# A change to a kernel

A Trainium2 kernel in raw Bass. Each change is traced through the code before it is run; then its result is given, and at the end why.

## The reference

~~~python
import numpy as np
import jax
import jax.numpy as jnp
def _softmax(x, axis=-1):
    return jax.nn.softmax(x, axis=axis)
def _gelu(x):
    return jax.nn.gelu(x, approximate=True)
def _silu(x):
    return jax.nn.silu(x)
def _sigmoid(x):
    return jax.nn.sigmoid(x)
def _layernorm(x, axis=-1, eps=1e-5):
    m = jnp.mean(x, axis=axis, keepdims=True)
    v = jnp.var(x, axis=axis, keepdims=True)
    return (x - m) / jnp.sqrt(v + eps)
def _scatter_add(tgt, idx, src, axis=0):
    return tgt.at[idx].add(src)
def _segment_sum(src, seg, n):
    return jax.ops.segment_sum(src, seg, n)
kernel_name = 'mk_adj_preln_d1_adj_256_915fe2'
def setup_inputs(seed: int = 0):
    np.random.seed(seed)
    _w = jnp.asarray
    def _rec_inputs():
        import jax
        import jax.numpy as jnp
        _gk = jax.random.key(seed)
        x = -0.0005207 + 1.001 * jax.random.normal(jax.random.fold_in(_gk, 1), (8192, 256), jnp.float32)
        _w = (1.0 + jnp.arange(8192, dtype=jnp.float32)) ** -0.5
        _w = _w / _w.mean()
        _pij = jnp.clip(0.00195312 * _w[:, None] * _w[None, :], 0.0, 1.0)
        _a = jax.random.uniform(jax.random.fold_in(_gk, 2), (8192, 8192)) < _pij
        adj = _a.astype(jnp.int32)
        return x, adj
    x, adj = _rec_inputs()
    def _L0_gnn_setup():
        import jax, jax.numpy as jnp
        import numpy as np
        N, D = (8192, 256)
        NEG_BIG = -9000000000000000.0
        key = jax.random.key(seed)
        k1, k2, k3 = jax.random.split(key, 3)
        h = jax.random.normal(k1, (N, D), dtype=jnp.float32)
        adj = jax.random.randint(k2, (N, N), 0, 2, dtype=jnp.int32)
        bound = np.sqrt(6.0 / (2 * D + 1)).astype(np.float32)
        a = jax.random.uniform(k3, (2 * D, 1), dtype=jnp.float32, minval=-bound, maxval=bound)
        return {'h': h, 'adj': adj, 'a': a}
    _L0_gnn_all = _L0_gnn_setup()
    _L0_gnn_in = {k: v for k, v in _L0_gnn_all.items() if k in ('a', )}
    del _L0_gnn_all
    return {
        "x": x,
        "adj": adj,
        "L0_gnn_a": _L0_gnn_in["a"],
    }
def reference(x, adj, L0_gnn_a):
    import jax
    import jax.numpy as jnp
    def _L0_gnn_ref(h, adj, a):
        import jax, jax.numpy as jnp
        import numpy as np
        N, D = (8192, 256)
        NEG_BIG = -9000000000000000.0
        d = h.shape[1]
        h1 = h @ a[:d]
        h2 = h @ a[d:]
        e = jax.nn.leaky_relu(h1 + h2.T, negative_slope=0.01)
        attention = jnp.where(adj > 0, e, NEG_BIG)
        attention = jax.nn.softmax(attention, axis=1)
        return attention @ h
    h = jnp.maximum(_layernorm(x, axis=-1), 0.0)
    x = x + _L0_gnn_ref(h, adj, L0_gnn_a)
    return x
_drawn_inputs = setup_inputs
def setup_inputs(seed=0):
    import zlib
    import numpy as np
    out = dict(_drawn_inputs(seed))
    spreads = {}
    factors = {}
    for name, (base, spread) in spreads.items():
        noise = np.random.default_rng([zlib.crc32(name.encode()), seed]).standard_normal(out[name].shape)
        drawn = base * np.exp(spread * noise) if base else spread * noise
        out[name] = jnp.asarray(drawn.astype(out[name].dtype))
    for name, factor in factors.items():
        out[name] = (out[name] * factor).astype(out[name].dtype)
    return out
~~~

## The kernel

This version passes the check below.

~~~python
import concourse.bass as bass
from concourse import mybir
from contextlib import ExitStack
def masked_graph_attention(nc, x, adj, a, out):
    f32, f32r, i32, i8 = mybir.dt.float32, mybir.dt.float32r, mybir.dt.int32, mybir.dt.int8
    f8 = mybir.dt.float8e5
    ALU = mybir.AluOpType
    ACT = mybir.ActivationFunctionType
    ds = bass.ds
    P = 128
    N, D = x.shape
    G = 4
    BLK = P * G
    NB = N // BLK
    NI = NB // 2
    NT = N // P
    CI, PI = 2, 4
    CB, PB = CI * NI, PI * NI
    NTOT = NB * NI
    PAIR = 2 * BLK
    WC = D + 2
    HL, LL = 4, 2
    PS = 128
    EPS = 1e-5
    SLOPE = 0.01
    HEADROOM = 35.0
    x_v = x.rearrange("(c p e) d -> c p (e d)", p=P, e=G)
    out_v = out.rearrange("(c p e) d -> c p (e d)", p=P, e=G)
    adj_v = adj.rearrange("(b p t) j -> b p t j", p=P, t=G)
    a_row = a.rearrange("k o -> o k")
    ctx = ExitStack()
    with ctx:
        def sb(name, shape, dt):
            return ctx.enter_context(nc.sbuf_tensor(name, shape, dt))
        def pb(name, shape, dt):
            return ctx.enter_context(nc.psum_tensor(name, shape, dt))
        def sem(name):
            return ctx.enter_context(nc.semaphore(name))
        h_hi = sb("h_hi", [P, NT, WC], f32r)
        h_lo = sb("h_lo", [P, NT, WC], f32r)
        adj_in = sb("adj_in", [P, CI, G, BLK], i32)
        mask8 = sb("mask8", [P, CI, G, BLK], f8)
        mask_words = mask8[:, :, :, :].rearrange("p c t j -> p (c t j)").bitcast(f32).rearrange(
            "p (c t w) -> p c t w", c=CI, t=G)
        E = sb("E", [P, PAIR], f32)
        W = sb("W", [P, 2, PAIR], f32)
        w_hi = sb("w_hi", [P, HL, PAIR], f32r)
        w_lo = sb("w_lo", [P, LL, PAIR], f32r)
        r_rep = sb("r_rep", [P, 2, BLK], f32)
        rb = sb("rb", [P, G, P], f32)
        ident = sb("ident", [P, P], f32)
        ones = sb("ones", [P, P], f32)
        a_rep = sb("a_rep", [P, 2 * D], f32)
        xb = sb("xb", [P, G, D], f32)
        hb = sb("hb", [P, G, D], f32)
        hsum = hb[:, 0, :]
        stage = sb("stage", [P, G, WC], f32)
        hacc = stage[:, :, 0:D]
        r_all = sb("r_all", [P, NT], f32)
        q_all = sb("q_all", [P, NT], f32)
        bst = sb("bst", [P, G, 6], f32)
        mv = sb("mv", [P, G, 2], f32)
        rstd = sb("rstd", [P, G], f32)
        mhalf = sb("mhalf", [P, G], f32)
        h12 = sb("h12", [P, 2, G], f32)
        anorm = sb("anorm", [P, 2], f32)
        nshift = sb("nshift", [P, 2], f32)
        nsum = sb("nsum", [P, 1], f32)
        floor = sb("floor", [P, 1], f32)
        eps = sb("eps", [P, G], f32)
        d_now = sb("d_now", [P, G], f32)
        half = sb("half", [P, 2], f32)
        zrow = sb("zrow", [P, G], f32)
        den = sb("den", [P, G], f32)
        rinv = sb("rinv", [P, G], f32)
        acc = pb("acc", [P, G, 512], f32)
        T = pb("T", [P, CI, BLK], f32)
        T8 = T[:, :, :].rearrange("p c w -> p (c w)").bitcast(i8).rearrange("p (c i e) -> p c e i", c=CI, e=G)
        rep = pb("rep", [P, BLK], f32)
        hs_ps = pb("hs_ps", [P, 512], f32)
        junk = hs_ps[:, :].rearrange("p (u d) -> p u d", u=2)
        s_a = sem("a_loaded")
        s_adj = [sem(f"adj_loaded{i}") for i in range(CI)]
        s_x = sem("x_loaded")
        s_const = sem("constants_ready")
        s_pool = sem("pool_step")
        s_mask = sem("mask_ready")
        s_gate = sem("convert_gate")
        s_vgate = sem("aggregate_gate")
        s_T = sem("mask_transposed")
        s_e = sem("e_ready")
        s_w = sem("w_ready")
        s_hi = sem("hi_ready")
        s_lo = sem("lo_ready")
        s_lop = sem("lo_pool_ready")
        s_used = sem("pair_used")
        s_acc = sem("acc_done")
        s_free = sem("acc_evacuated")
        s_den = sem("den_step")
        s_rinv = sem("rinv_ready")
        s_fin = sem("finish_step")
        s_o = sem("out_ready")
        s_stored = sem("out_stored")
        s_rb = sem("rb_ready")
        s_rep = sem("rep_ready")
        s_rr = sem("r_rep_ready")
        s_bn = sem("bn_done")
        s_st = sem("stats_ready")
        s_rs = sem("rstd_ready")
        s_z = sem("normed")
        s_h = sem("h_ready")
        s_dot = sem("row_sums_done")
        s_ex = sem("exps_ready")
        s_hacc = sem("hacc_done")
        s_g = sem("scaled_ready")
        s_hh = sem("h_hi_ready")
        s_hl = sem("h_lo_ready")
        s_ns = sem("nshift_ready")
        s_fl = sem("floor_ready")
        s_hp = sem("hsum_psum_ready")
        s_hs = sem("hsum_ready")
        block = ctx.enter_context(nc.Block())
        def run(eng, iteration):
            def one(b, first_block, last_block):
                iteration(b, 0, first_block, last_block, True, False)
                with eng.Fori(1, NI - 1) as it:
                    iteration(b, it, first_block, last_block, False, False)
                iteration(b, NI - 1, first_block, last_block, False, True)
            one(0, True, False)
            with eng.Fori(1, NB - 1) as b:
                one(b, False, False)
            one(NB - 1, False, True)
        @block.sync
        def _(sp):
            def load_x(c):
                sp.dma_start(xb[:, :, :].rearrange("p e d -> p (e d)"), x_v[c]).then_inc(s_x, 16)
            def load_adj(b, it, kc, wait):
                n = b * NI + it
                if wait:
                    sp.wait_ge(s_mask, n * CI + kc - 1)
                sp.dma_start(adj_in[:, kc, :, :], adj_v[b, :, :, ds((it * CI + kc) * BLK, BLK)]).then_inc(
                    s_adj[kc], 16)
            def residual(b):
                if not isinstance(b, int) or b > 0:
                    sp.wait_ge(s_stored, 16 * b)
                else:
                    sp.wait_ge(s_z, NB)
                sp.dma_start(xb[:, :, :].rearrange("p e d -> p (e d)"), x_v[b]).then_inc(s_x, 16)
            def store(b):
                sp.wait_ge(s_o, b + 1)
                sp.dma_start(out_v[b], xb[:, :, :].rearrange("p e d -> p (e d)")).then_inc(s_stored, 16)
            def iteration(b, it, first_block, last_block, first, last):
                for kc in range(CI):
                    if first_block:
                        c = it * CI + kc
                        if not (first and kc == 0):
                            sp.wait_ge(s_z, c)
                        load_x(c)
                        if first and kc == 0:
                            sp.dma_start(a_rep[:, :], a_row.partition_broadcast(P)).then_inc(s_a, 16)
                    load_adj(b, it, kc, not (first_block and first))
                if first and not first_block:
                    residual(b - 1)
                if last and not first_block:
                    store(b - 1)
            run(sp, iteration)
            residual(NB - 1)
            store(NB - 1)
            sp.wait_ge(s_stored, 16 * NB)
        @block.gpsimd
        def _(pool):
            nc.gpsimd.memset(ident[:], 0.0).then_inc(s_pool, 1)
            nc.gpsimd.memset(ones[:], 1.0)
            nc.gpsimd.memset(mhalf[:], -0.5)
            nc.gpsimd.memset(half[:], 0.5)
            nc.gpsimd.memset(eps[:], EPS)
            nc.gpsimd.memset(hacc, 0.0)
            nc.gpsimd.memset(h_hi[:, :, D + 1:WC].bitcast(f32), 0.0)
            nc.gpsimd.memset(h_lo[:, :, D + 1:WC].bitcast(f32), 0.0)
            pool.wait_ge(s_pool, 1)
            nc.gpsimd.affine_select(out=ident[:], in_=ident[:], compare_op=ALU.not_equal, fill=1.0, base=0,
                                    pattern=[[-1, P]], channel_multiplier=1).then_inc(s_const, 1)
            pool.wait_ge(s_const, 1)
            pool.wait_ge(s_dot, 2)
            nc.gpsimd.tensor_tensor(nshift[:], anorm[:], half[:], ALU.pow).then_inc(s_pool, 1)
            pool.wait_ge(s_pool, 2)
            nc.gpsimd.tensor_scalar(anorm[:], nshift[:], -(1.0 - SLOPE) * float(D) ** 0.5, HEADROOM,
                                    ALU.mult, ALU.add).then_inc(s_pool, 1)
            pool.wait_ge(s_pool, 3)
            nc.gpsimd.tensor_scalar(nshift[:], anorm[:], 0.0, None, ALU.min).then_inc(s_pool, 1)
            pool.wait_ge(s_pool, 4)
            nc.gpsimd.tensor_tensor(nsum[:], nshift[:, 0:1], nshift[:, 1:2], ALU.add).then_inc(s_ns, 1)
            def norm(c):
                pool.wait_ge(s_st, c + 1)
                if not isinstance(c, int) or c > 0:
                    pool.wait_ge(s_z, c)
                nc.gpsimd.tensor_tensor(rstd[:], mv[:, :, 1], eps[:], ALU.add).then_inc(s_pool, 1)
                pool.wait_ge(s_pool, 5 + c)
                nc.gpsimd.tensor_tensor(rstd[:], rstd[:], mhalf[:], ALU.pow).then_inc(s_rs, 1)
            def scale(c):
                pool.wait_ge(s_h, c + 1)
                nc.gpsimd.tensor_tensor(hacc, hacc, hb[:, :, :], ALU.add).then_inc(s_hacc, 1)
                pool.wait_ge(s_ex, c + 1)
                pool.wait_ge(s_hacc, c + 1)
                nc.gpsimd.tensor_tensor(hb[:, :, :], hb[:, :, :], d_now[:].unsqueeze(2).to_broadcast([P, G, D]),
                                        ALU.mult).then_inc(s_g, 1)
            def spread_r(b):
                if isinstance(b, int) and b == 0:
                    pool.wait_ge(s_ex, 1)
                else:
                    pool.wait_ge(s_rep, b)
                pool.wait_ge(s_const, 1)
                nc.gpsimd.tensor_copy(rb[:, :, :], r_all[:, ds(G * b, G)].unsqueeze(2).to_broadcast([P, G, P])
                                      ).then_inc(s_rb, 1)
            def subtract(g, k, early):
                pool.wait_ge(s_hi, g + 1)
                if not early:
                    pool.wait_ge(s_used, g + 1 - LL)
                nc.gpsimd.tensor_tensor(w_lo[:, k % LL, PAIR - PS:PAIR], W[:, k % 2, PAIR - PS:PAIR],
                                        w_hi[:, k % HL, PAIR - PS:PAIR].bitcast(f32), ALU.subtract).then_inc(s_lop, 1)
            def finish(b):
                pool.wait_ge(s_rinv, b + 1)
                pool.wait_ge(s_x, 16 * (NB + b + 1))
                if isinstance(b, int) and b == 0:
                    pool.wait_ge(s_hs, 1)
                for t in range(G):
                    u = stage[:, t, 0:D]
                    nc.gpsimd.tensor_tensor(hb[:, 1, :], hsum, zrow[:, t:t + 1].to_broadcast([P, D]), ALU.mult).then_inc(s_fin, 1)
                    pool.wait_ge(s_fin, 3 * (G * b + t) + 1)
                    nc.gpsimd.tensor_tensor(u, u, hb[:, 1, :], ALU.add).then_inc(s_fin, 1)
                    pool.wait_ge(s_fin, 3 * (G * b + t) + 2)
                    nc.gpsimd.tensor_tensor(hb[:, 2, :], u, rinv[:, t:t + 1].to_broadcast([P, D]), ALU.mult).then_inc(s_fin, 1)
                    pool.wait_ge(s_fin, 3 * (G * b + t) + 3)
                    last = nc.gpsimd.tensor_tensor(xb[:, t, :], xb[:, t, :], hb[:, 2, :], ALU.add)
                last.then_inc(s_o, 1)
            def iteration(b, it, first_block, last_block, first, last):
                n = b * NI + it
                if first and not last_block and first_block:
                    norm(0)
                    scale(0)
                    spread_r(0)
                    norm(1)
                    scale(1)
                if last and not last_block:
                    spread_r(b + 1)
                for k in range(PI):
                    if first_block and not last:
                        c = it * CI + k // 2 + 2
                        if k % 2 == 0:
                            norm(c)
                        else:
                            scale(c)
                    subtract(n * PI + k, k, first_block and first and k < LL)
                if first and not first_block:
                    finish(b - 1)
            run(pool, iteration)
            finish(NB - 1)
        @block.scalar
        def _(act):
            act.wait_ge(s_ns, 1)
            nc.scalar.activation(floor[:], nsum[:], ACT.Exp).then_inc(s_fl, 1)
            def relu(c):
                act.wait_ge(s_dot, 2 * G * (c + 1) + 2)
                hf = hb[:, :, :].rearrange("p e d -> p (e d)")
                nc.scalar.activation(hf, hf, ACT.Relu).then_inc(s_h, 1)
            def exps(c):
                k = ds(G * c, G)
                act.wait_ge(s_dot, 2 * G * (c + 1) + 2)
                nc.scalar.activation(r_all[:, k], h12[:, 0, :], ACT.Exp, bias=nshift[:, 0:1], scale=1.0 - SLOPE)
                nc.scalar.activation(q_all[:, k], h12[:, 1, :], ACT.Exp, bias=nshift[:, 1:2], scale=1.0 - SLOPE)
                nc.scalar.activation(d_now[:], h12[:, 1, :], ACT.Exp, scale=SLOPE).then_inc(s_ex, 1)
            def round_h(c):
                act.wait_ge(s_g, c + 1)
                act.wait_ge(s_ex, c + 1)
                nc.scalar.activation(h_hi[:, ds(G * c, G), 0:D], hb[:, :, :], ACT.Copy)
                nc.scalar.activation(h_hi[:, ds(G * c, G), D], d_now[:], ACT.Copy).then_inc(s_hh, 1)
            def convert(n, kc, wait):
                act.wait_ge(s_adj[kc], 16 * (n + 1))
                if wait:
                    act.wait_ge(s_T, n * CI + kc - 1)
                act.sem_inc(s_gate, 1)
                nc.scalar.activation(mask8[:, kc, :, :].rearrange("p t j -> p (t j)"),
                                     adj_in[:, kc, :, :].rearrange("p t j -> p (t j)"),
                                     ACT.Copy, bias=-0.5, scale=1.0, saturate=False).then_inc(s_mask, 1)
            def round_w(g, k, wait):
                act.wait_ge(s_w, g + 1)
                if wait:
                    act.wait_ge(s_used, g + 1 - HL)
                nc.scalar.activation(w_hi[:, k % HL, :], W[:, k % 2, :], ACT.Copy).then_inc(s_hi, 1)
            def copy_r(b):
                act.wait_ge(s_rep, b + 1)
                if not isinstance(b, int) or b > 1:
                    act.wait_ge(s_w, (b - 1) * PB)
                nc.scalar.activation(r_rep[:, b % 2, :], rep[:, :], ACT.Copy).then_inc(s_rr, 1)
            def evacuate(b):
                for t in range(G):
                    if t < G - 1:
                        act.wait_ge(s_acc, (G - 1) * b + t + 1)
                    else:
                        act.wait_ge(s_used, (b + 1) * PB)
                    if t == 0:
                        if isinstance(b, int) and b == 0:
                            act.wait_ge(s_hs, 1)
                        else:
                            act.wait_ge(s_o, b)
                    nc.scalar.activation(stage[:, t, :], acc[:, t, 0:WC], ACT.Copy).then_inc(s_free, 1)
            def iteration(b, it, first_block, last_block, first, last):
                n = b * NI + it
                if first_block and first:
                    for c in range(2):
                        exps(c)
                        relu(c)
                        if c == 0:
                            copy_r(0)
                        round_h(c)
                    convert(0, 0, False)
                for kc in range(CI):
                    if not (last_block and last and kc == 1):
                        convert(n + (kc + 1) // CI, (kc + 1) % CI, not (first_block and first and kc == 0))
                    for k in (2 * kc, 2 * kc + 1):
                        round_w(n * PI + k, k, not (first_block and first))
                        if first_block and not last:
                            c = it * CI + kc + 2
                            if k % 2 == 0:
                                exps(c)
                                relu(c)
                            else:
                                round_h(c)
                        if first and not first_block and k == 1:
                            evacuate(b - 1)
                if last and not last_block:
                    copy_r(b + 1)
                    if first_block:
                        act.wait_ge(s_hp, 1)
                        nc.scalar.activation(hsum, hs_ps[:, 0:D], ACT.Copy).then_inc(s_hs, 1)
            run(act, iteration)
            evacuate(NB - 1)
        @block.vector
        def _(dve):
            def stats(c):
                dve.wait_ge(s_x, 16 * (c + 1))
                if not isinstance(c, int) or c > 0:
                    dve.wait_ge(s_rs, c)
                for e in range(G):
                    last = nc.vector.bn_stats(bst[:, e, :], xb[:, e, :])
                last.then_inc(s_bn, 1)
                dve.wait_ge(s_bn, c + 1)
                dve.sem_inc(s_vgate, 1)
                for e in range(G):
                    last = nc.vector.bn_aggr(mv[:, e, :], bst[:, e, :])
                last.then_inc(s_st, 1)
            def normalise(c):
                dve.wait_ge(s_rs, c + 1)
                dve.wait_ge(s_st, c + 1)
                if not isinstance(c, int) or c > 0:
                    dve.wait_ge(s_hh, c)
                    dve.wait_ge(s_hl, c)
                    dve.wait_ge(s_ex, c)
                for e in range(G):
                    last = nc.vector.tensor_scalar(hb[:, e, :], xb[:, e, :], mv[:, e, 0:1], rstd[:, e:e + 1],
                                                   ALU.subtract, ALU.mult)
                last.then_inc(s_z, 1)
                dve.wait_ge(s_z, c + 1)
                for e in range(G):
                    for j in range(2):
                        dve.wait_ge(s_dot, 2 * G * c + 2 * e + j + 1)
                        nc.vector.scalar_tensor_tensor(junk[:, j, :], hb[:, e, :], 0.0, a_rep[:, j * D:(j + 1) * D],
                                                       ALU.max, ALU.mult, accum_out=h12[:, j, e:e + 1]
                                                       ).then_inc(s_dot, 1)
            def rest_h(c):
                dve.wait_ge(s_hh, c + 1)
                nc.vector.tensor_tensor(h_lo[:, ds(G * c, G), D], d_now[:],
                                        h_hi[:, ds(G * c, G), D].bitcast(f32), ALU.subtract)
                nc.vector.tensor_tensor(h_lo[:, ds(G * c, G), 0:D], hb[:, :, :],
                                        h_hi[:, ds(G * c, G), 0:D].bitcast(f32), ALU.subtract).then_inc(s_hl, 1)
            def factors(b, c, g, k):
                if not isinstance(g, int) or g > 0:
                    dve.wait_ge(s_w, g)
                for u in range(2):
                    e = 2 * (k % 2) + u
                    last = nc.vector.tensor_scalar(E[:, u * BLK:(u + 1) * BLK], r_rep[:, b % 2, :],
                                                   q_all[:, ds(G * c + e, 1)], floor[:], ALU.mult, ALU.max)
                last.then_inc(s_e, 1)
            def weights(c_tot, g, k, wait):
                dve.wait_ge(s_T, c_tot + 1)
                dve.wait_ge(s_e, g + 1)
                if wait:
                    dve.wait_ge(s_lo, g - 1)
                    dve.wait_ge(s_lop, g - 1)
                kc = k // 2
                e0 = 2 * (k % 2)
                nc.vector.scalar_tensor_tensor(W[:, k % 2, :].rearrange("p (e i) -> p e i", e=2),
                                               T8[:, kc, e0:e0 + 2, :], 0.0,
                                               E[:, :].rearrange("p (e i) -> p e i", e=2),
                                               ALU.is_gt, ALU.mult).then_inc(s_w, 1)
            def subtract(g, k, early):
                dve.wait_ge(s_hi, g + 1)
                if not early:
                    dve.wait_ge(s_used, g + 1 - LL)
                nc.vector.tensor_tensor(w_lo[:, k % LL, 0:PAIR - PS], W[:, k % 2, 0:PAIR - PS],
                                        w_hi[:, k % HL, 0:PAIR - PS].bitcast(f32), ALU.subtract).then_inc(s_lo, 1)
            def denominators(b):
                dve.wait_ge(s_free, G * (b + 1))
                if not isinstance(b, int) or b > 0:
                    dve.wait_ge(s_o, b)
                nc.vector.tensor_scalar(zrow[:], stage[:, :, D], 0.0, None, ALU.is_equal).then_inc(s_den, 1)
                dve.wait_ge(s_den, 2 * b + 1)
                nc.vector.scalar_tensor_tensor(den[:], zrow[:], float(N), stage[:, :, D],
                                               ALU.mult, ALU.add).then_inc(s_den, 1)
                dve.wait_ge(s_den, 2 * b + 2)
                nc.vector.reciprocal(rinv[:], den[:]).then_inc(s_rinv, 1)
            dve.wait_ge(s_a, 16)
            for j in range(2):
                nc.vector.scalar_tensor_tensor(junk[:, j, :], a_rep[:, j * D:(j + 1) * D], 1.0,
                                               a_rep[:, j * D:(j + 1) * D], ALU.mult, ALU.mult,
                                               accum_out=anorm[:, j:j + 1]).then_inc(s_dot, 1)
            for c in range(2):
                stats(c)
                normalise(c)
                rest_h(c)
            dve.wait_ge(s_fl, 1)
            def iteration(b, it, first_block, last_block, first, last):
                n = b * NI + it
                if first:
                    dve.wait_ge(s_rr, b + 1)
                for k in range(PI):
                    kc = k // 2
                    g = n * PI + k
                    c = it * CI + kc
                    prologue = first_block and not last
                    if prologue and k % 2 == 0:
                        stats(c + 2)
                    factors(b, c, g, k)
                    if not (first_block and first and k < 2):
                        subtract(g - 2, (k + 2) % 4, first_block and first)
                    weights(n * CI + kc, g, k, not (first_block and first and k < 2))
                    if prologue and k % 2 == 0:
                        normalise(c + 2)
                    if prologue and k % 2 == 1:
                        rest_h(c + 2)
                if first and not first_block:
                    denominators(b - 1)
            run(dve, iteration)
            for k in range(2, 4):
                subtract(NTOT * PI - 4 + k, k, False)
            denominators(NB - 1)
        @block.tensor
        def _(pe):
            pe.wait_ge(s_const, 1)
            def transpose_mask(n, kc, wait):
                g = n * CI + kc
                pe.wait_ge(s_mask, g + 1)
                if wait:
                    pe.wait_ge(s_w, 2 * (g - 1))
                for t in range(G):
                    last = nc.tensor.transpose(T[:, kc, t * P:(t + 1) * P], mask_words[:, kc, t, :], ident[:])
                last.then_inc(s_T, 1)
            def lay_out_r(b):
                pe.wait_ge(s_rb, b + 1)
                if not isinstance(b, int) or b > 0:
                    pe.wait_ge(s_rr, b)
                for t in range(G):
                    last = nc.tensor.transpose(rep[:, t * P:(t + 1) * P], rb[:, t, :], ident[:])
                last.then_inc(s_rep, 1)
            def products(b, c, g, k, start, stop, fresh):
                pe.wait_ge(s_hi, g + 1)
                pe.wait_ge(s_lo, g + 1)
                pe.wait_ge(s_lop, g + 1)
                for t in range(G):
                    if start and not fresh:
                        pe.wait_ge(s_free, G * (b - 1) + t + 1)
                    for u in range(2):
                        tile = G * c + 2 * (k % 2) + u
                        cols = slice(u * BLK + t * P, u * BLK + (t + 1) * P)
                        rhs_hi = h_hi[:, ds(tile, 1), :].rearrange("p o w -> p (o w)")
                        rhs_lo = h_lo[:, ds(tile, 1), :].rearrange("p o w -> p (o w)")
                        nc.tensor.matmul(acc[:, t, 0:WC], w_hi[:, k % HL, cols], rhs_hi,
                                         start=start and u == 0, stop=False)
                        nc.tensor.matmul(acc[:, t, 0:WC], w_hi[:, k % HL, cols], rhs_lo, start=False, stop=False)
                        last = nc.tensor.matmul(acc[:, t, 0:WC], w_lo[:, k % LL, cols], rhs_hi,
                                                start=False, stop=stop and u == 1)
                    if stop and t < G - 1:
                        last.then_inc(s_acc, 1)
                last.then_inc(s_used, 1)
            def iteration(b, it, first_block, last_block, first, last):
                n = b * NI + it
                if first_block and first:
                    lay_out_r(0)
                    transpose_mask(0, 0, False)
                    transpose_mask(0, 1, False)
                if last and not last_block:
                    lay_out_r(b + 1)
                    if first_block:
                        pe.wait_ge(s_hacc, NB)
                        for e in range(G):
                            mm = nc.tensor.matmul(hs_ps[:, 0:D], ones[:], stage[:, e, 0:D],
                                                  start=(e == 0), stop=(e == G - 1))
                        mm.then_inc(s_hp, 1)
                for k in range(PI):
                    kc = k // 2
                    c = it * CI + kc
                    if first_block:
                        pe.wait_ge(s_hl, c + 1)
                    products(b, c, n * PI + k, k, first and k == 0, last and k == PI - 1, first_block)
                    if k % 2 == 0 and not (last_block and last):
                        transpose_mask(n + 1, kc, True)
            run(pe, iteration)
_INS = ['x', 'adj', 'L0_gnn_a']
def kernel(**inputs):
    import numpy as _np
    import concourse.bacc as _bacc
    from concourse import mybir as _mybir
    from concourse.bass_utils import run_bass_kernel_spmd as _run
    nc = _bacc.Bacc("TRN2", target_bir_lowering=False, num_devices=1)
    arrays, args = {}, []
    for name in _INS:
        v = _np.ascontiguousarray(inputs[name])
        arrays[f"in_{name}_dram"] = v
        args.append(nc.dram_tensor(f"in_{name}_dram", v.shape, _mybir.dt.from_np(v.dtype), kind="ExternalInput").ap())
    shape = inputs["x"].shape
    args.append(nc.dram_tensor("out_dram", shape, _mybir.dt.from_np(_np.dtype("float32")), kind="ExternalOutput").ap())
    masked_graph_attention(nc, *args)
    r = _run(nc, [arrays], core_ids=[0])
    return r.results[0]["out_dram"]
~~~

## The check

Each version is built for the chip and then run in the instruction-level simulator with its race detector on. The run must end, and the outputs must be finite and agree with the reference within bounds. A version can fail by a data race, a semaphore race, a deadlock, NaN or inf, wrong values, a read of memory that it has not written, or a refusal by the build. The simulator fills memory that was never written with NaN and refuses most reads of bytes that still belong to an earlier tile. The race detector takes semaphore waits and drains, with what follows from them, as order. Queue order serves between TensorE's matmuls and transposes, except in the row-tile case below; on another engine it does not order a compute instruction's write after an earlier compute instruction's read, whatever the distance. It also counts as data races, when nothing orders them, two engines on one PSUM bank and 32-partition quadrant, reads included; two matmuls from different row tiles of one tiling mode into one bank and quadrant; and two Pool instructions in which different Q7 cores both read or both write the same 16 partitions, the cores being counted from each operand's start partition. A wait on an engine's compute instruction covers its earlier compute instructions. Most reads of SBUF or PSUM bytes last written under another tensor's name are refused, padding included.

## Change 1, to the kernel above

~~~diff
--- before.py
+++ after.py
@@ -20,7 +20,8 @@
     PAIR = 2 * BLK
     WC = D + 2
     HL, LL = 4, 2
-    PS = 128
+    PS = 256
+    ENDING = {0: [0, 1], 1: [2], 2: [3], 3: []}
     EPS = 1e-5
     SLOPE = 0.01
     HEADROOM = 35.0
@@ -42,18 +43,19 @@
         mask8 = sb("mask8", [P, CI, G, BLK], f8)
         mask_words = mask8[:, :, :, :].rearrange("p c t j -> p (c t j)").bitcast(f32).rearrange(
             "p (c t w) -> p c t w", c=CI, t=G)
-        E = sb("E", [P, PAIR], f32)
+        E = sb("E", [P, 2, PAIR], f32)
         W = sb("W", [P, 2, PAIR], f32)
         w_hi = sb("w_hi", [P, HL, PAIR], f32r)
         w_lo = sb("w_lo", [P, LL, PAIR], f32r)
-        r_rep = sb("r_rep", [P, 2, BLK], f32)
-        rb = sb("rb", [P, G, P], f32)
+        r_rep = sb("r_rep", [P, BLK], f32)
         ident = sb("ident", [P, P], f32)
         ones = sb("ones", [P, P], f32)
         a_rep = sb("a_rep", [P, 2 * D], f32)
         xb = sb("xb", [P, G, D], f32)
         hb = sb("hb", [P, G, D], f32)
-        hsum = hb[:, 0, :]
+        hmean, hshare = hb[:, 0, :], hb[:, 1, :]
+        rb_later = hb[:, 2:4, :].rearrange("p a (u i) -> p (a u) i", i=P)
+        rb_first = W[:, 1, 0:BLK].rearrange("p (t i) -> p t i", t=G)
         stage = sb("stage", [P, G, WC], f32)
         hacc = stage[:, :, 0:D]
         r_all = sb("r_all", [P, NT], f32)
@@ -99,6 +101,7 @@
         s_den = sem("den_step")
         s_rinv = sem("rinv_ready")
         s_fin = sem("finish_step")
+        s_y = sem("rows_normalised")
         s_o = sem("out_ready")
         s_stored = sem("out_stored")
         s_rb = sem("rb_ready")
@@ -146,9 +149,6 @@
                 else:
                     sp.wait_ge(s_z, NB)
                 sp.dma_start(xb[:, :, :].rearrange("p e d -> p (e d)"), x_v[b]).then_inc(s_x, 16)
-            def store(b):
-                sp.wait_ge(s_o, b + 1)
-                sp.dma_start(out_v[b], xb[:, :, :].rearrange("p e d -> p (e d)")).then_inc(s_stored, 16)
             def iteration(b, it, first_block, last_block, first, last):
                 for kc in range(CI):
                     if first_block:
@@ -159,13 +159,10 @@
                         if first and kc == 0:
                             sp.dma_start(a_rep[:, :], a_row.partition_broadcast(P)).then_inc(s_a, 16)
                     load_adj(b, it, kc, not (first_block and first))
-                if first and not first_block:
-                    residual(b - 1)
-                if last and not first_block:
-                    store(b - 1)
+                    if kc == 0 and first and not first_block:
+                        residual(b - 1)
             run(sp, iteration)
             residual(NB - 1)
-            store(NB - 1)
             sp.wait_ge(s_stored, 16 * NB)
         @block.gpsimd
         def _(pool):
@@ -208,9 +205,12 @@
                 if isinstance(b, int) and b == 0:
                     pool.wait_ge(s_ex, 1)
                 else:
+                    if isinstance(b, int) and b == 1:
+                        pool.wait_ge(s_hl, NB)
                     pool.wait_ge(s_rep, b)
                 pool.wait_ge(s_const, 1)
-                nc.gpsimd.tensor_copy(rb[:, :, :], r_all[:, ds(G * b, G)].unsqueeze(2).to_broadcast([P, G, P])
+                rb = rb_first if isinstance(b, int) and b == 0 else rb_later
+                nc.gpsimd.tensor_copy(rb, r_all[:, ds(G * b, G)].unsqueeze(2).to_broadcast([P, G, P])
                                       ).then_inc(s_rb, 1)
             def subtract(g, k, early):
                 pool.wait_ge(s_hi, g + 1)
@@ -218,21 +218,14 @@
                     pool.wait_ge(s_used, g + 1 - LL)
                 nc.gpsimd.tensor_tensor(w_lo[:, k % LL, PAIR - PS:PAIR], W[:, k % 2, PAIR - PS:PAIR],
                                         w_hi[:, k % HL, PAIR - PS:PAIR].bitcast(f32), ALU.subtract).then_inc(s_lop, 1)
-            def finish(b):
-                pool.wait_ge(s_rinv, b + 1)
-                pool.wait_ge(s_x, 16 * (NB + b + 1))
-                if isinstance(b, int) and b == 0:
-                    pool.wait_ge(s_hs, 1)
-                for t in range(G):
-                    u = stage[:, t, 0:D]
-                    nc.gpsimd.tensor_tensor(hb[:, 1, :], hsum, zrow[:, t:t + 1].to_broadcast([P, D]), ALU.mult).then_inc(s_fin, 1)
-                    pool.wait_ge(s_fin, 3 * (G * b + t) + 1)
-                    nc.gpsimd.tensor_tensor(u, u, hb[:, 1, :], ALU.add).then_inc(s_fin, 1)
-                    pool.wait_ge(s_fin, 3 * (G * b + t) + 2)
-                    nc.gpsimd.tensor_tensor(hb[:, 2, :], u, rinv[:, t:t + 1].to_broadcast([P, D]), ALU.mult).then_inc(s_fin, 1)
-                    pool.wait_ge(s_fin, 3 * (G * b + t) + 3)
-                    last = nc.gpsimd.tensor_tensor(xb[:, t, :], xb[:, t, :], hb[:, 2, :], ALU.add)
-                last.then_inc(s_o, 1)
+            def finish(b, t):
+                i = G * b + t
+                if t == 0:
+                    pool.wait_ge(s_x, 16 * (NB + b + 1))
+                pool.wait_ge(s_y, i + 1)
+                nc.gpsimd.tensor_tensor(xb[:, t, :], xb[:, t, :], stage[:, t, 0:D], ALU.add).then_inc(s_fin, 1)
+                pool.wait_ge(s_fin, i + 1)
+                nc.gpsimd.tensor_tensor(xb[:, t, :], xb[:, t, :], hshare, ALU.add).then_inc(s_o, 1)
             def iteration(b, it, first_block, last_block, first, last):
                 n = b * NI + it
                 if first and not last_block and first_block:
@@ -251,10 +244,12 @@
                         else:
                             scale(c)
                     subtract(n * PI + k, k, first_block and first and k < LL)
-                if first and not first_block:
-                    finish(b - 1)
+                    if last and not first_block:
+                        for t in ENDING[k]:
+                            finish(b - 1, t)
             run(pool, iteration)
-            finish(NB - 1)
+            for t in range(G):
+                finish(NB - 1, t)
         @block.scalar
         def _(act):
             act.wait_ge(s_ns, 1)
@@ -289,9 +284,9 @@
                 nc.scalar.activation(w_hi[:, k % HL, :], W[:, k % 2, :], ACT.Copy).then_inc(s_hi, 1)
             def copy_r(b):
                 act.wait_ge(s_rep, b + 1)
-                if not isinstance(b, int) or b > 1:
-                    act.wait_ge(s_w, (b - 1) * PB)
-                nc.scalar.activation(r_rep[:, b % 2, :], rep[:, :], ACT.Copy).then_inc(s_rr, 1)
+                if not isinstance(b, int) or b > 0:
+                    act.wait_ge(s_e, b * PB)
+                nc.scalar.activation(r_rep[:, :], rep[:, :], ACT.Copy).then_inc(s_rr, 1)
             def evacuate(b):
                 for t in range(G):
                     if t < G - 1:
@@ -300,10 +295,21 @@
                         act.wait_ge(s_used, (b + 1) * PB)
                     if t == 0:
                         if isinstance(b, int) and b == 0:
-                            act.wait_ge(s_hs, 1)
+                            act.wait_ge(s_hp, 1)
                         else:
-                            act.wait_ge(s_o, b)
+                            act.wait_ge(s_o, G * b)
                     nc.scalar.activation(stage[:, t, :], acc[:, t, 0:WC], ACT.Copy).then_inc(s_free, 1)
+            def normalise(b, t):
+                i = G * b + t
+                if t == 0:
+                    act.wait_ge(s_rinv, b + 1)
+                if not isinstance(b, int) or i > 0:
+                    act.wait_ge(s_o, i)
+                nc.scalar.activation(stage[:, t, 0:D], stage[:, t, 0:D], ACT.Copy, scale=rinv[:, t:t + 1])
+                nc.scalar.activation(hshare, hmean, ACT.Copy, scale=zrow[:, t:t + 1]).then_inc(s_y, 1)
+            def store(b):
+                act.wait_ge(s_o, G * (b + 1))
+                act.dma_start(out_v[b], xb[:, :, :].rearrange("p e d -> p (e d)")).then_inc(s_stored, 16)
             def iteration(b, it, first_block, last_block, first, last):
                 n = b * NI + it
                 if first_block and first:
@@ -318,7 +324,16 @@
                     if not (last_block and last and kc == 1):
                         convert(n + (kc + 1) // CI, (kc + 1) % CI, not (first_block and first and kc == 0))
                     for k in (2 * kc, 2 * kc + 1):
+                        if last and not last_block and k == 2:
+                            copy_r(b + 1)
+                            if first_block:
+                                act.wait_ge(s_hp, 1)
+                                nc.scalar.activation(hmean, hs_ps[:, 0:D], ACT.Copy, scale=1.0 / N
+                                                     ).then_inc(s_hs, 1)
                         round_w(n * PI + k, k, not (first_block and first))
+                        if last and not first_block:
+                            for t in ENDING[k]:
+                                normalise(b - 1, t)
                         if first_block and not last:
                             c = it * CI + kc + 2
                             if k % 2 == 0:
@@ -328,13 +343,13 @@
                                 round_h(c)
                         if first and not first_block and k == 1:
                             evacuate(b - 1)
-                if last and not last_block:
-                    copy_r(b + 1)
-                    if first_block:
-                        act.wait_ge(s_hp, 1)
-                        nc.scalar.activation(hsum, hs_ps[:, 0:D], ACT.Copy).then_inc(s_hs, 1)
+                if last and not first_block:
+                    store(b - 1)
             run(act, iteration)
             evacuate(NB - 1)
+            for t in range(G):
+                normalise(NB - 1, t)
+            store(NB - 1)
         @block.vector
         def _(dve):
             def stats(c):
@@ -373,12 +388,12 @@
                                         h_hi[:, ds(G * c, G), D].bitcast(f32), ALU.subtract)
                 nc.vector.tensor_tensor(h_lo[:, ds(G * c, G), 0:D], hb[:, :, :],
                                         h_hi[:, ds(G * c, G), 0:D].bitcast(f32), ALU.subtract).then_inc(s_hl, 1)
-            def factors(b, c, g, k):
-                if not isinstance(g, int) or g > 0:
-                    dve.wait_ge(s_w, g)
+            def factors(c, g, k):
+                if not isinstance(g, int) or g > 1:
+                    dve.wait_ge(s_w, g - 1)
                 for u in range(2):
                     e = 2 * (k % 2) + u
-                    last = nc.vector.tensor_scalar(E[:, u * BLK:(u + 1) * BLK], r_rep[:, b % 2, :],
+                    last = nc.vector.tensor_scalar(E[:, k % 2, u * BLK:(u + 1) * BLK], r_rep[:, :],
                                                    q_all[:, ds(G * c + e, 1)], floor[:], ALU.mult, ALU.max)
                 last.then_inc(s_e, 1)
             def weights(c_tot, g, k, wait):
@@ -391,7 +406,7 @@
                 e0 = 2 * (k % 2)
                 nc.vector.scalar_tensor_tensor(W[:, k % 2, :].rearrange("p (e i) -> p e i", e=2),
                                                T8[:, kc, e0:e0 + 2, :], 0.0,
-                                               E[:, :].rearrange("p (e i) -> p e i", e=2),
+                                               E[:, k % 2, :].rearrange("p (e i) -> p e i", e=2),
                                                ALU.is_gt, ALU.mult).then_inc(s_w, 1)
             def subtract(g, k, early):
                 dve.wait_ge(s_hi, g + 1)
@@ -402,11 +417,10 @@
             def denominators(b):
                 dve.wait_ge(s_free, G * (b + 1))
                 if not isinstance(b, int) or b > 0:
-                    dve.wait_ge(s_o, b)
+                    dve.wait_ge(s_y, G * b)
                 nc.vector.tensor_scalar(zrow[:], stage[:, :, D], 0.0, None, ALU.is_equal).then_inc(s_den, 1)
                 dve.wait_ge(s_den, 2 * b + 1)
-                nc.vector.scalar_tensor_tensor(den[:], zrow[:], float(N), stage[:, :, D],
-                                               ALU.mult, ALU.add).then_inc(s_den, 1)
+                nc.vector.tensor_tensor(den[:], zrow[:], stage[:, :, D], ALU.add).then_inc(s_den, 1)
                 dve.wait_ge(s_den, 2 * b + 2)
                 nc.vector.reciprocal(rinv[:], den[:]).then_inc(s_rinv, 1)
             dve.wait_ge(s_a, 16)
@@ -419,10 +433,10 @@
                 normalise(c)
                 rest_h(c)
             dve.wait_ge(s_fl, 1)
+            dve.wait_ge(s_rr, 1)
+            factors(0, 0, 0)
             def iteration(b, it, first_block, last_block, first, last):
                 n = b * NI + it
-                if first:
-                    dve.wait_ge(s_rr, b + 1)
                 for k in range(PI):
                     kc = k // 2
                     g = n * PI + k
@@ -430,9 +444,15 @@
                     prologue = first_block and not last
                     if prologue and k % 2 == 0:
                         stats(c + 2)
-                    factors(b, c, g, k)
                     if not (first_block and first and k < 2):
                         subtract(g - 2, (k + 2) % 4, first_block and first)
+                    if k < PI - 1:
+                        factors(it * CI + (k + 1) // 2, g + 1, k + 1)
+                    elif not last:
+                        factors(it * CI + CI, g + 1, 0)
+                    elif not last_block:
+                        dve.wait_ge(s_rr, b + 2)
+                        factors(0, g + 1, 0)
                     weights(n * CI + kc, g, k, not (first_block and first and k < 2))
                     if prologue and k % 2 == 0:
                         normalise(c + 2)
@@ -459,6 +479,7 @@
                 pe.wait_ge(s_rb, b + 1)
                 if not isinstance(b, int) or b > 0:
                     pe.wait_ge(s_rr, b)
+                rb = rb_first if isinstance(b, int) and b == 0 else rb_later
                 for t in range(G):
                     last = nc.tensor.transpose(rep[:, t * P:(t + 1) * P], rb[:, t, :], ident[:])
                 last.then_inc(s_rep, 1)
~~~

### Trace

1. The diff, in order.
- `PS` goes from 128 to 256 and `ENDING` is new.
- `E` gains two halves, `r_rep` loses one, and `rb` goes. New views are `hmean`, `hshare`, `rb_later` over `hb`, and `rb_first` over `W`.
- Semaphore `s_y` is added.
- SP loses `store`, and `residual(b - 1)` moves from after both `load_adj` calls to after the `kc == 0` one.
- Pool: `spread_r` gains `s_hl` and new targets, and `finish` is split per `t`.
- ACT: `copy_r` waits `s_e` and moves to `k == 2`. `normalise` and `store` are new, and `evacuate` has new waits.
- DVE: `factors` runs one pair ahead, and `denominators` changes.
- PE: `lay_out_r` picks its source.

2. Constants: NB=16, NI=8, CI=2, PI=4, PB=32, BLK=512, PAIR=1024. Space per partition: `E` +4096 bytes, `r_rep` -2048, `rb` -2048, so no growth. `PS=256` splits each pair at column 768 for both engines. The ranges 0:768 and 768:1024 are disjoint and PE waits both `s_lo` and `s_lop`.

3. Can `E` be overwritten while read? `factors` for pair g writes half g%2, last read by `weights(g-2)`. The wait is `s_w >= g-1`, which covers weights 0..g-2. For g=0 and g=1 each half is fresh. For g=32 the wait is 31, covering weights(30). This closes.

4. Is one `r_rep` enough? `copy_r(1)` waits `s_e >= 32`, which is all factors of block 0. `factors(31)` is issued in DVE's trip g=30, after `subtract(28)`, which needs `s_hi >= 29` and `s_used >= 27`. Both come without ACT passing `k == 2`. `s_rep >= 2` comes from PE's `lay_out_r(1)`, after products(27), which needs subtract(27), issued in trip g=29. DVE waits `s_rr >= 2` only in trip g=31. No cycle appears, and a middle block shifts every count of pairs by 32, and `s_rep` and `s_rr` by 1.

5. `rb_first` is `W[:, 1, 0:512]`. Pool writes it, PE reads it, then `weights(1)` overwrites it. DVE first waits `s_rr >= 1`, which follows `s_rep >= 1`, so PE's reads are done. `rb_later` has four groups of 128 over rows 2 and 3 of `hb`. `spread_r(1)` gets integer 1 and waits `s_hl >= 16`, after `rest_h(15)`, the last prologue reader. Later fills wait `s_rep >= b`. Closed.

6. Is `hmean` written too early? ACT first waits `s_rep >= 2`, which carries `s_hl >= 16`, and then `s_hp >= 1`. Its later ACT read is ordered through `s_free`, DVE, and `s_rinv`. `hshare` at row i waits `s_o >= i`, so Pool has finished the previous one. Pool waits `s_y >= i+1`, then `s_fin >= i+1` before the second add. For i = 0, 1, 2, 3 the two engines alternate, so `ENDING` at k=0 does not lock.

7. `evacuate(b)` waits `s_o >= 4b`, after Pool's last read of `stage`. `denominators` waits `s_y >= 4b`, after ACT's reads of `zrow` and `rinv`. An empty row gets den 0+1 and adds `hmean` with scale 1; another row gets scale 0. The values are right. ACT's `store` waits `s_o >= 4(b+1)`. The later `residual` waits `s_stored`, which closes `xb` for b at least 1.

8. Now the moved `residual`. In block 1, `b` is the `Fori` variable, so `residual(b - 1)` is symbolic and takes the branch `sp.wait_ge(s_stored, 16 * b)`. With the value 0 this is a wait for 0. The branch `sp.wait_ge(s_z, NB)` is never taken for this call. What then keeps the DMA into `xb` after DVE's last prologue reads, `stats(15)` and `normalise(15)`?

9. SP's own earlier waits are the candidates. `load_x(15)`, in block 0 at it=7, kc=1, waits `s_z >= 15` only. `load_adj(7, 1)` waits `s_mask >= 14`. Then block 1, it=0, n=8, kc=0 waits `s_mask >= 8*2+0-1 = 15`. After that comes `residual`.

10. What does `s_mask >= 15` carry? The fifteenth conversion is `convert(7, 0)`. ACT issues it in trip it=6 at kc=1, before the k=2 and k=3 work. By then ACT has done `exps(14)`, `relu(14)`, `round_w(25)` and `round_h(14)`. Those carry `s_g >= 15`, `s_dot` for chunk 14 and `s_w >= 26`. The conversion waits `s_T >= 13` and `s_adj[0] >= 128`. None carries `s_z >= 16`.

11. Where is DVE? `stats(15)` and `normalise(15)` are in trip it=6, k=2. `s_w >= 26` shows only that weights(25), of k=1, is done. So DVE's `bn_stats` of chunk 15 and its `tensor_scalar(hb[:, e, :], xb[:, e, :], ...)` may still be ahead when SP issues `x_v[0]` into `xb`. Even the landing of `load_x(15)` is unknown to SP, so two DMA writes to `xb` are also unordered. The Trainium skill's DMA page says two DMAs are not ordered by sharing an engine or queue; only a completion semaphore orders them.

12. Did the old position cover this? There, kc=1 had waited `s_mask >= 8*2+1-1 = 16`, which is `convert(7, 1)`, issued by ACT in trip it=7 after `round_h(15)`. That needs `s_g >= 16`, and so Pool's `scale(15)` after `s_h >= 16`, hence `s_z >= 16`. The move up by one `kc` takes exactly this cover away.

13. The same gap touches `s_x`: `stats(15)` waits `s_x >= 256`, and the early residual's increments could help meet it. The residual's writes to `xb` come before its own increments, so the data conflict is met first.

14. Weighing: the buffer reuse and the ACT/Pool alternation hold. The fault is the residual load in block 1 against DVE's chunk 15 reads of `xb`, unordered on every schedule as far as waits go. The semaphore overlap on `s_x` ranks second. The forecast is a data race on `xb`.

Verdict before the run: it fails with a data race (chance of passing: 7 in 100).

### Result

The version failed with a data race.

~~~text
RaceCondition: Single-core race (core 0)
WRITE(xb) without proper synchronization with prior op READ(xb) which is DVE instruction #437, but this WRITE is only synchronized with DVE instructions through #434. The current op is SDMA packets on HWDGE queue of SP (qSPDynamicHW) engines 0,1,2,3,4,5,6,7,8,9,10,11,12,13,14,15 (#34 on engine 0).
Prior Instruction I-1566 : DVE BNStats wait:S[rstd_ready]>=R[DVE_tmp_1415] out=[dt.float32@bst_set:[[24, 128], [1, 6]]] in=[dt.float32@xb_set:[[1024, 128], [1, 256]]] 
Current Instruction I-129 :  SP DMACopy out=[dt.float32@xb_set:[[1024, 128], [1, 1024]], R64[SP_bcreg0_lo:SP_bcreg0_hi]] in=[dt.float32@in_x_dram_set:R[SP_tmp_127][[1024, 128], [1, 1024]], R64[SP_bcreg0_lo:SP_bcreg0_hi]] queue=qSPDynamicHW mode=Copy oob_is_err=True cce_op=AluOpType.bypass single_packet=False ant_dge_precooked=True  update:S[x_loaded]+=16
~~~

## Trying a fix

Steps 8 to 11 found this fault. The message's write I-129 is the early residual load on SP; its read I-1566, DVE #437, is a prologue `bn_stats`, while SP's order reaches only #434. The repair must give the symbolic branch of `residual` the missing `s_z` wait.

~~~diff
--- before.py
+++ after.py
@@ -145,8 +145,7 @@
                     s_adj[kc], 16)
             def residual(b):
+                sp.wait_ge(s_z, NB)
                 if not isinstance(b, int) or b > 0:
                     sp.wait_ge(s_stored, 16 * b)
-                else:
-                    sp.wait_ge(s_z, NB)
                 sp.dma_start(xb[:, :, :].rearrange("p e d -> p (e d)"), x_v[b]).then_inc(s_x, 16)
             def iteration(b, it, first_block, last_block, first, last):
~~~

`s_z >= 16` covers both DVE readers of chunk 15 and, through DVE's wait for `s_x >= 256`, the landing of `load_x(15)`. The increments of `s_x` by `residual` then come after that wait too. `normalise(15)` needs no load behind the new wait, so no cycle arises, and in later blocks the wait is already met. The main risk is a fault that the early stop hid in the one-row alternation, the reused `hb` rows or the scaled copies. Chance of passing: 87 in 100.

The patched version passed the check.

The run confirms that `sp.wait_ge(s_z, NB)` closes the race and that no later fault stops the simulator; it was not run on a chip. This cures the fault. The early place of `residual` stays, and the new wait asks nothing more of SP's later loads: the next one, `load_adj` with `kc == 1`, already waits for `s_mask >= 16`, which carries `s_z >= 16`. "The repair must give" is too strong: moving the call back behind the `kc == 1` load would restore `s_mask >= 16`, which carries `s_z >= 16` (not run).

## Why change 1 failed

The rule comes from the check and the code: a DMA write needs waits or drains, direct or through what follows from them, that put it after the earlier reads of other engines. Before the change, `s_mask >= 16` protected the chunk 15 reads of `xb`, since `convert(7, 1)` comes behind `round_h(15)`. A chip could be harmed: the Trainium skill's page on DMA bandwidth and descriptors says that only completion semaphores order DMAs, so `x_v[0]` could mix with chunk 15 (not run).

The trace in hindsight. The cause was reached as it happened. Steps 8 to 11 decided it, and they hold: the wait for 0, then `s_mask >= 15` carrying only `s_w >= 26` for this buffer. Step 12 named the cover that was lost, and its counts of 15 and 16 recount correctly. The second fault of step 13, early `s_x` increments that could help meet the 256 of `stats(15)`, is real in the failing code. The patched version does not have it, because `s_z >= 16` comes before the residual. Since that version changes only the order before the residual load and passes, the simulator bears out what steps 3 to 7 say of `E`, `r_rep`, `rb_later` and `hshare`.

To carry over. When a load is moved earlier past another load's wait, compute what that wait carried for the reused buffer. Check also whether a guard written for an integer 0 is ever reached when the call comes with a loop register.
